# A change to a kernel

A Trainium2 kernel in raw Bass. Each change is traced through the code before it is run; then its result is given, and at the end why.

## The inputs

From the reference program:

~~~python
kernel_name = 'mk_seq_preln_d2_jaxref_r8_5db1d4'
~~~

The reference program's inputs, by name, type and shape:

~~~text
L0_attn_x: float32 [4, 512, 256]
L0_attn_Wq: float32 [256, 256]
L0_attn_bq: float32 [256]
L0_attn_Wkv: float32 [32, 256]
L0_attn_bkv: float32 [32]
L0_ffn_gate_w: float32 [2, 256]
L0_ffn_w_gate: float32 [2, 1024, 256]
L0_ffn_w_up: float32 [2, 1024, 256]
L0_ffn_w_down: float32 [2, 256, 1024]
L1_attn_W_xproj: float32 [48, 256]
L1_attn_W_dt: float32 [256, 32]
L1_attn_b_dt: float32 [256]
L1_attn_A_log: float32 [256, 8]
L1_attn_D_param: float32 [256]
L1_ffn_gate_w: float32 [64, 256]
L1_ffn_w_gate: float32 [64, 256, 176]
L1_ffn_w_up: float32 [64, 256, 176]
L1_ffn_w_down: float32 [64, 176, 256]
L1_ffn_sh_gate: float32 [352, 256]
L1_ffn_sh_up: float32 [352, 256]
L1_ffn_sh_down: float32 [256, 352]
~~~

## The kernel

This version passes the check below. Parts that the changes do not touch are left out, as marked.

~~~python
from contextlib import ExitStack
import concourse.bass as bass
from concourse import mybir
F32 = mybir.dt.float32
U32 = mybir.dt.uint32
I32 = mybir.dt.int32
ALU = mybir.AluOpType
ACT = mybir.ActivationFunctionType
AX = mybir.AxisListType.X
P = 128
B, L, D = 4, 512, 256
N = B * L
J = L // P
K = D // P
H, HD = 16, 16
QKV = D + 2 * HD
FF = 1024
HALF = FF // 512
S0 = J + 1
SLOTS = S0 * P
STEPS = S0 * HALF
NS = 8
R = D // 8
GROUP = 2
GROUPS = K * NS // GROUP
C_ON_VECTOR = (B - 2, B - 1)
E, CAP, TOPK, F1 = 64, 64, 6, 176
FC = F1 // 2
PAIRS = E // 2
RING = 8
RING_IN_BIG = 5
ROW_RING = 8
# ... lines 33 to 39 stand in the diff
LN = 3 * J + 3 + 3 * NEWTON
AT_DIFF, AT = J + 4, J + 9
RT_SEL, RT_DIFF, RT = 10, 11, 22
LOG1P = [0.999999995, -0.49999904, 0.33330004, -0.249545589, 0.196781173, -0.153118631, 0.106142647,
# ... lines 44 to 50 stand in the diff
    def __init__(self, slots):
        self.slots, self.k, self.wide = slots, 0, False
    def next(self, uses=1):
        k = self.k
        self.free_at = k - (0 if self.wide else 1)
        self.wide = uses > 1
        self.k += uses
        return k % self.slots, k
    def so_far(self):
        return self.k
def wait_from_one(eng, sem, count):
    if not isinstance(count, int) or count > 0:
        eng.wait_ge(sem, count)
def wait_apart(eng, passed, *waits):
    for sem, value in waits:
        wait_from_one(eng, sem, value)
    if any(not isinstance(v, int) for _, v in waits):
        eng.sem_inc(passed, 1)
def build(nc, x, wq_t, bq, wkv_t, bkv, gate0, wg0_t, wu0_t, wd0_t, wx_t, wdt_t, b_dt, a_log, d_par,
          gate1_t, wg1, wu1, wd1, shg_t, shu_t, shd_t, out):
    with ExitStack() as ctx:
        def sb(name, shape, dt=F32):
            return ctx.enter_context(nc.sbuf_tensor(name, shape, dt))
        def ps(name):
            return ctx.enter_context(nc.psum_tensor(name, [P, 512], F32))
        def sem(name):
            return ctx.enter_context(nc.semaphore(name))
        x_res = sb("x_res", [P, B * J, D])
        ident = sb("ident", [P, P])
        before_me = sb("before_me", [P, P])
        ones = sb("ones", [P, P])
        tok_local = sb("tok_local", [P, J])
# ... lines 83 to 89 stand in the diff
        big = sb("big", [P, 2 * K * 2 * FF + 2 * 8 * D])
        gu0 = big[:, 0:2 * K * 2 * FF].rearrange("p (e k g f) -> p e k g f", e=2, k=K, g=2)
        dn0 = big[:, 2 * K * 2 * FF:].rearrange("p (e c d) -> p e c d", e=2, c=8)
        front_sizes = dict(xn_f=J * D, front_t=K * S0 * P, xn_t=K * J * P, act_buf=4 * 512, mix=J * D, xs=S0 * D)
        front_area = sb("front_area", [P, sum(front_sizes.values())])
        in_front, start = {}, 0
        for name, size in front_sizes.items():
            in_front[name] = front_area[:, start:start + size]
# ... lines 98 to 100 left out
        for q in range(RING):
            area, n = (big, q) if q < RING_IN_BIG else (front_area, q - RING_IN_BIG)
# ... lines 103 to 132 left out
        xs = in_front["xs"].rearrange("p (s d) -> p s d", s=S0)
        sig = sb("sig", [P, 2, 512])
        xf = sb("xf", [P, J, XW])
        back_t = sb("back_t", [P, K, J, P])
        y_fm = back_t[:].rearrange("p k j t -> p k (j t)")
        x_dbl = sb("x_dbl", [R + 2 * NS, L])
        bc = sb("bc", [P, 2 * NS, L])
        sp_z = sb("sp_z", [P, K, L])
        hsh_t = sb("hsh_t", [P, 3, L])
# ... lines 142 to 148 stand in the diff
        hs = sb("hs", [P, 2, GROUP, L])
        y_half = sb("y_half", [P, L])
        sc = sb("sc", [P, J, E])
        sc66 = sb("sc66", [P, J, E + 2])
# ... lines 153 to 164 stand in the diff
            at[0] += n
            return area[:, at[0] - n:at[0]]
        ids_t = carve(E)
        xg = [carve(XW) for _ in range(ROW_RING)]
        xg_t = carve(2 * K * P).rearrange("p (s k t) -> p s k t", s=2, k=K)
# ... lines 170 to 188 stand in the diff
        w_ssm_loaded = sem("w_ssm_loaded")
        w_tail_loaded = sem("w_tail_loaded")
        pool_consts = sem("pool_consts")
        dve_consts = sem("dve_consts")
        a_ready = sem("a_ready")
        scratch_clear = sem("scratch_clear")
# ... lines 195 to 197 left out
        misc_moved = sem("misc_moved")
# ... lines 199 to 229 left out
        gate_steps = sem("gate_steps")
        gate_exp = sem("gate_exp")
        scores_copied = sem("scores_copied")
# ... lines 233 to 238 stand in the diff
        xg_loaded = [sem(f"xg_loaded{i}") for i in range(ROW_RING)]
        xg_turned = sem("xg_turned")
        xgt_ready = sem("xgt_ready")
        gu1_filled = sem("gu1_filled")
        tanh1_ready = sem("tanh1_ready")
        silu1_steps = sem("silu1_steps")
        h1_ready = sem("h1_ready")
        h1_turned = sem("h1_turned")
# ... lines 247 to 254 stand in the diff
                 ("B", "ssm_delta", 0), ("F", "ffn", 1),
                 ("B", "ssm", 0), ("A", "attn_qkv"),
                 ("F", "ffn", 2), ("B", "ssm", 1), ("B", "ssm_delta", 1), ("F", "ffn", 3), ("B", "ssm", 2),
                 ("A", "attn_score"), ("F", "ffn", 4), ("B", "ssm", 3), ("A", "attn_add"),
                 ("F", "ffn", 5), ("B", "ssm", 4), ("A", "route_gate"), ("F", "ffn", 6), ("B", "ssm", 5),
                 ("F", "ffn", 7), ("A", "route_slots"), ("B", "ssm", 6),
                 ("F", "ffn", 8), ("B", "ssm", 7), ("F", "ffn", 9),
                 ("B", "ssm_skip"), ("R", "rounds", 1), ("B", "ssm_out"), ("F", "ffn_tail"), ("B", "gates_in"),
                 ("R", "rounds", 2), ("B", "gates"), ("B", "places"), ("B", "shared", 0), ("L", "rounds", 0),
# ... lines 264 to 269 left out
        MISCS = dict(attn_qkv=J, route_slots=1, ssm_proj=1 + K, gates=1, shared_out=2)
# ... lines 271 to 274 left out
        def run(eng, stages, skips=()):
            def turn_of(batch, sides):
                for side, name, s in order:
                    if side not in sides:
                        continue
                    for ring, uses, mine in skips:
                        if name not in mine and in_stage(uses, name, s):
                            ring.next(uses[name])
                    if name in stages:
                        stages[name](batch + AHEAD[side], s)
            batches = {"A": range(B), "F": range(B), "B": range(B), "R": range(B - 1), "L": [B - 1],
                       "N": range(B)}
            for turn_no in range(-2, B):
                turn_of(turn_no, [side for side in AHEAD if turn_no + AHEAD[side] in batches[side]])
# ... lines 289 to 299 left out
        def _(sp):
            _, misc, _, _ = rings()
# ... lines 302 to 304 left out
            sp.dma_start(x_res[:, 0:J, :], xv[:, 0:J, :]).then_inc(x_loaded[0], 16)
            sp.dma_start(w_qkv[:, :, 0:D], wq_t.rearrange("(k p) n -> p k n", p=P)).then_inc(w_attn_loaded, 16)
            sp.dma_start(w_qkv[:, :, D:QKV], wkv_t.rearrange("(k p) n -> p k n", p=P)).then_inc(w_attn_loaded, 16)
            sp.dma_start(b_qkv[:, 0:D], row(bq, D)).then_inc(w_attn_loaded, 16)
            sp.dma_start(b_qkv[:, D:QKV], row(bkv, 2 * HD)).then_inc(w_attn_loaded, 16)
            sp.dma_start(g0_row[:].rearrange("p e d -> p (e d)"),
                         row(gate0.rearrange("e d -> (e d)"), 2 * D)).then_inc(w_attn_loaded, 16)
# ... lines 312 to 316 left out
            for b in range(1, B):
                sp.dma_start(x_res[:, b * J:(b + 1) * J, :], xv[:, b * J:(b + 1) * J, :]).then_inc(x_loaded[b], 16)
# ... lines 319 to 328 left out
            def ffn_load(b, _):
                wait_apart(sp, passed["sp"], (rows_sorted, (b + 1) * 16 * J))
                wait_apart(sp, passed["sp"], (x_after_ffn, b * J))
                sp.dma_start(xs, sorted_dram.rearrange("(s p) d -> p s d", p=P)).then_inc(sorted_loaded, 16)
            def ffn_out(b, _):
                wait_apart(sp, passed["sp"], (down_moved, (b + 1) * S0))
                wait_apart(sp, passed["sp"], (yt_loaded, b * 16 * J))
                sp.dma_start(ysorted_dram.rearrange("(s p) d -> p s d", p=P), xs).then_inc(ys_stored, 16)
            def ssm_proj(b, _):
                _, use = misc.next(1 + K)
                wait_apart(sp, passed["sp"], (misc_moved, use + 1))
                sp.dma_start(bc_dram, x_dbl[R:R + 2 * NS, :]).then_inc(bc_stored, 16)
                wait_apart(sp, passed["sp"], (bc_stored, (b + 1) * 16))
                wait_apart(sp, passed["sp"], (hc_ready, b * GROUPS))
                sp.dma_start(bc[:].rearrange("p n l -> p (n l)"),
                             bc_dram.rearrange("(o n) l -> o (n l)", o=1).broadcast_to([P, 2 * NS * L])
                             ).then_inc(bc_loaded, 16)
            def places(b, _):
# ... lines 347 to 357 stand in the diff
                elif isinstance(p, int) and p < RING:
                    sp.wait_ge(x_after_ffn, B * J)
                else:
                    wait_apart(sp, passed["sp"], (down1_filled, p - RING + 1))
# ... lines 362 to 364 left out
                                 ).then_inc(pair_loaded[q % RING], 16)
                sp.dma_start(dn1[q % RING], wd1.rearrange("(n e) (c p) d -> p n (e c) d", e=2, p=FC)[:, p, :, :]
                             ).then_inc(pair_loaded[q % RING], 16)
# ... lines 368 to 388 stand in the diff
            nc.gpsimd.affine_select(out=ident[:], in_=ident[:], compare_op=ALU.not_equal, fill=1.0, base=0,
                                    pattern=[[-1, P]], channel_multiplier=1).then_inc(pool_consts, 1)
            nc.gpsimd.affine_select(out=before_me[:], in_=ones[:], compare_op=ALU.is_gt, fill=0.0, base=0,
# ... lines 392 to 412 stand in the diff
                for j in range(J):
                    pool.indirect_dma_start(sorted_dram, bass.IndirectOffsetOnAxis(slot_new[:, j:j + 1], 0),
                                            xn_f[:, j, :], None).then_inc(rows_sorted, 16)
            def ffn_out(b, _):
                wait_apart(pool, passed["pool"], (slot_kept, (b + 1) * 2), (ys_stored, (b + 1) * 16))
                for j in range(J):
                    pool.indirect_dma_start(xs[:, j, :], None, ysorted_dram,
                                            bass.IndirectOffsetOnAxis(slot_idx[:, j:j + 1], 0)).then_inc(yt_loaded, 16)
            def ssm_delta(b, c):
                pool.wait_ge(z_steps, (b * K + c + 1) * ZS)
                tt(sp_z[:, c, :], delta[:, c, :], y_fm[:, c, :], ALU.mult).then_inc(du_ready, 1)
# ... lines 424 to 426 left out
            def ssm_skip(b, _):
                xn = xf[:, :, 0:D]
                tt(xn, xn, d_row[:].unsqueeze(1).broadcast_to([P, J, D]), ALU.mult).then_inc(skip_steps, 1)
                pool.wait_ge(skip_steps, b * 2 + 1)
                xb = x_res[:, bass.ds(b * J, J), :]
                tt(xb, xb, xn, ALU.add).then_inc(skip_steps, 1)
            def delta_b(b, g):
# ... lines 434 to 436 left out
                tt(hs[:, g % 2, :, :], sp_z[:, c, :].unsqueeze(1).broadcast_to([P, GROUP, L]), bc[:, n0:n0 + GROUP, :],
                   ALU.mult).then_inc(dbu_ready, 1)
            def ssm(b, g):
                if g + 1 < GROUPS:
                    delta_b(b, g + 1)
                if b not in C_ON_VECTOR:
                    pool.wait_ge(scanned, b * GROUPS + g + 1)
                    n0 = NS + g % (NS // GROUP) * GROUP
                    tt(hs[:, g % 2, :, :], hs[:, g % 2, :, :], bc[:, n0:n0 + GROUP, :], ALU.mult
                       ).then_inc(hc_ready, 1)
            def gates(b, _):
                wait_apart(pool, passed["pool"], (gate_steps, (b + 1) * GT))
                nc.gpsimd.tensor_copy(xf[:, :, D:XW], sc66[:, :, 0:E]).then_inc(scores_copied, 1)
            def fetch(p):
                pool.indirect_dma_start(xg[p % ROW_RING], None, table,
                                        bass.IndirectOffsetOnAxis(idx_get[:, p:p + 1], 0)
                                        ).then_inc(xg_loaded[p % ROW_RING], 16)
# ... lines 454 to 479 stand in the diff
            expert_of, gu_use, h_use = {}, {}, {}
            def transposes(blocks, *ready):
                slot, use = turn.next()
                wait_apart(pe, passed["pe"], (turn_moved, use - 1), *ready)
                for col, rows, width, src in blocks:
                    mm = pe.transpose(turn_ps[slot][0:width, col:col + rows], src, ident[0:rows, 0:rows])
                mm.then_inc(turn_filled, 1)
            def turn_tiles(src, tiles):
                for j0 in range(0, tiles, 2):
# ... lines 489 to 491 left out
            def attn_turn(b, _):
                if b == 0:
                    pe.wait_ge(pool_consts, 10)
                    pe.wait_ge(w_attn_loaded, 16 * 5)
                pe.wait_ge(ln_steps[0], (b + 1) * LN)
                turn_tiles(xn_f, J)
            def attn_qkv(b, _):
                for j in range(J):
                    _, use = misc.next()
                    wait_from_one(pe, misc_moved, use)
                    for k in range(K):
                        mm = pe.matmul(misc_ps[:, 0:QKV], xn_attn_t[:, k, j, :], w_qkv[:, k, :],
                                       start=(k == 0), stop=(k == K - 1))
                    mm.then_inc(misc_filled, 1)
            def route_slots(b, _):
                pe.wait_ge(route_steps, b * RT + RT_SEL)
                _, use = misc.next()
                wait_from_one(pe, misc_moved, use)
                pe.matmul(misc_ps[:, 0:J], before_me[:], rt[:, 6, 0:J], start=True, stop=True)
                pe.matmul(misc_ps[:, J:2 * J], ones[:], rt[:, 6, 0:J], start=True, stop=True).then_inc(misc_filled, 1)
            def ffn_in(b, _):
                if b == 0:
                    pe.wait_ge(w_ffn_loaded, 16 * 6)
                wait_apart(pe, passed["pe"], (route_steps, (b + 1) * RT))
# ... lines 516 to 519 left out
            def gate_up(b, s):
                j, half = s // HALF, s % HALF
                slot, use = gu.next()
                gu_use[s] = use
                wait_from_one(pe, gu_used, gu.free_at)
                for g, bank in ((0, gate_ps[slot]), (1, up_ps[slot])):
                    for k in range(K):
                        mm = pe.matmul(bank[:], xs_t[:, k, j, :],
                                       gu0[:, expert_of[j], k, g, half * 512:(half + 1) * 512],
                                       start=(k == 0), stop=(k == K - 1))
                mm.then_inc(gu_filled, 1)
# ... lines 531 to 534 left out
            def down(b, s):
                j, half = s // HALF, s % HALF
                pe.wait_ge(turn_moved, h_use[s] + 1)
                if half == 0:
                    wait_from_one(pe, down_moved, b * S0 + j)
                for c in range(4):
                    mm = pe.matmul(down_ps[:, 0:D], h0_t[:, s % 2, c * P:(c + 1) * P],
# ... lines 542 to 559 left out
            def ssm_proj(b, _):
                _, use = misc.next()
                pe.wait_ge(misc_moved, use)
                for k in range(K):
                    mm = pe.matmul(misc_ps[0:R + 2 * NS, :], w_x[:, k, :], y_fm[:, k, :],
# ... lines 565 to 580 left out
            def gates(b, _):
                _, use = misc.next()
                pe.wait_ge(misc_moved, use)
                for j in range(J):
                    for k in range(K):
                        mm = pe.matmul(misc_ps[:, j * E:(j + 1) * E], back_t[:, k, j, :], w_g1[:, k, :],
                                       start=(k == 0), stop=(k == K - 1))
                mm.then_inc(misc_filled, 1)
            def places(b, _):
                transposes([(j * P, P, E, marked[:, j, 0:E]) for j in range(J)], (top_steps, (b + 1) * TOP))
            def shared(b, m):
                rows = SH_ROWS[m]
                slot, use = gu.next(2 if m == 2 else 1)
                pe.wait_ge(gu_used, gu.free_at)
                for g, bank in ((0, gate_ps[slot]), (1, up_ps[slot])):
                    for k in range(K):
                        mm = pe.matmul(bank[0:rows, :], w_sh[:, k, g, m * P:m * P + rows], y_fm[:, k, :],
                                       start=(k == 0), stop=(k == K - 1))
                    if g == 1 or m == 2:
                        mm.then_inc(gu_filled, 1)
            def shared_out(b, _):
                pe.wait_ge(gu_used, gu.so_far())
                for j0 in range(0, J, 2):
                    _, use = misc.next()
                    pe.wait_ge(misc_moved, use)
                    for jj in range(2):
                        for m, rows in enumerate(SH_ROWS):
                            mm = pe.matmul(misc_ps[:, jj * D:(jj + 1) * D],
                                           hsh_t[0:rows, m, (j0 + jj) * P:(j0 + jj + 1) * P],
                                           w_shd[0:rows, m, :], start=(m == 0), stop=(m == 2))
                    mm.then_inc(misc_filled, 1)
            def tables(b, _):
                pe.wait_ge(ids_steps, 3)
# ... lines 614 to 618 left out
            def turn_rows(p, slot, count):
                pe.wait_ge(xg_loaded[slot], 16 * count)
                wait_from_one(pe, xgt_ready, p)
                for k in range(K):
                    mm = pe.transpose(turn_ps[0][:, k * P:(k + 1) * P], xg[slot][:, k * P:(k + 1) * P], ident[:])
                mm.then_inc(xg_turned, 1)
            def gate_up1(p, q, i):
                pe.wait_ge(pair_loaded[q % RING], 48 * (i * (ROW_RING // RING) + q // RING + 1))
                pe.wait_ge(xgt_ready, p + 1)
                wait_from_one(pe, h1_ready, p - 1)
                for k in range(K):
                    for e in range(2):
                        mm = pe.matmul(gate_ps[q % 2][e * CAP:(e + 1) * CAP, 0:FSH],
                                       xg_t[:, q % 2, k, e * CAP:(e + 1) * CAP], gu1[q % RING][:, e * K + k, :],
                                       start=(k == 0), stop=(k == K - 1))
                mm.then_inc(gu1_filled, 1)
            def turn_h1(p, par):
                pe.wait_ge(h1_ready, p + 1)
                wait_from_one(pe, h1t_ready, p)
                for c in range(2):
                    mm = pe.transpose(turn_ps[1][0:FC, c * P:(c + 1) * P], h1[:, par, c * FC:(c + 1) * FC], ident[:])
                mm.then_inc(h1_turned, 1)
            def down1(p, slot):
                par = slot % 2
                pe.wait_ge(h1t_ready, p + 1)
                wait_from_one(pe, yo_halves, 2 * (p - 1))
                for c in range(2):
                    for e in range(2):
                        mm = pe.matmul(y_ps[par][e * CAP:(e + 1) * CAP, 0:D],
                                       h1_t[:, par, c, e * CAP:(e + 1) * CAP], dn1[slot % RING][:, e * 2 + c, :],
                                       start=(c == 0), stop=(c == 1))
                mm.then_inc(down1_filled, 1)
            def pair(p, q, i):
                gate_up1(p, q, i)
                if not isinstance(p, int) or p + 1 < PAIRS:
                    turn_rows(p + 1, (q + 1) % ROW_RING, i + 1 if q + 1 < ROW_RING else i + 2)
                if not isinstance(p, int) or p >= 1:
                    turn_h1(p - 1, (q - 1) % 2)
                if not isinstance(p, int) or p >= 2:
                    down1(p - 2, (q - 2) % ROW_RING)
            turn_rows(0, 0, 1)
            run_pairs(pe, pair)
# ... lines 661 to 666 stand in the diff
            turn, misc, gu, _ = rings()
            def move_turned(out_ap, of_bank):
                slot, use = turn.next()
                act.wait_ge(turn_filled, use + 1)
                nc.scalar.copy(out_ap, of_bank(turn_ps[slot])).then_inc(turn_moved, 1)
            def move_tiles(dst, tiles):
                for j0 in range(0, tiles, 2):
                    w = min(2, tiles - j0)
                    move_turned(dst[:, :, j0:j0 + w, :],
# ... lines 676 to 686 left out
            def half_tanh(rows, uses):
                slot, use = gu.next(uses)
# ... lines 689 to 694 left out
            def move_y(b, j):
                act.wait_ge(down_filled, b * S0 + j + 1)
                nc.scalar.copy(xs[:, j, :], down_ps[:, 0:D]).then_inc(down_moved, 1)
# ... lines 698 to 711 left out
            def ssm_proj(b, _):
# ... lines 713 to 715 left out
                nc.scalar.copy(x_dbl[:], misc_ps[0:R + 2 * NS, :]).then_inc(misc_moved, 1)
            def ssm_exp(b, _):
                act.wait_ge(z_ready, (b + 1) * K)
                nc.scalar.activation(sp_e, sp_z[:], ACT.Abs).then_inc(sp_funcs, 1)
                act.wait_ge(sp_funcs, b * 2 + 1)
                nc.scalar.activation(sp_e, sp_e, ACT.Exp, scale=-1.0).then_inc(sp_funcs, 1)
            def ssm(b, g):
# ... lines 723 to 727 left out
                    act.wait_ge(dve_consts, 1)
                wait_from_one(act, scanned, b * GROUPS + max(g - 1, 0))
                for n in range(GROUP):
# ... lines 731 to 737 stand in the diff
                move_tiles(back_t, J)
            def gates(b, _):
                _, use = misc.next()
                act.wait_ge(misc_moved, use + 1)
                nc.scalar.activation(sc[:], sc[:], ACT.Exp).then_inc(gate_exp, 1)
            def places(b, _):
# ... lines 744 to 763 left out
            def pair(p, q, i):
                act.wait_ge(gu1_filled, p + 1)
                wait_from_one(act, h1_ready, p - 1)
                nc.scalar.activation(sig1[:, q % 2, :], gate_ps[q % 2][:, 0:F1], ACT.Tanh, scale=0.5
                                     ).then_inc(tanh1_ready, 1)
                if not isinstance(p, int) or p + 1 < PAIRS:
                    move_rows(p + 1, (q + 1) % 2)
                if not isinstance(p, int) or p >= 1:
                    move_h1(p - 1, (q - 1) % 2)
# ... lines 773 to 778 stand in the diff
            tt, ts, stt = nc.vector.tensor_tensor, nc.vector.tensor_scalar, nc.vector.scalar_tensor_tensor
            reduce, recip = nc.vector.tensor_reduce, nc.vector.reciprocal
            def wide(ap, n):
                return ap.unsqueeze(2).broadcast_to([P, ap.shape[1], n])
            def norm(n, b, dst):
                s, w, mv = ln_steps[n], ln_w[n], ln_mv[n]
                for j in range(J):
                    nc.vector.bn_stats(ln_st[n][:, j, :], x_res[:, b * J + j, :]).then_inc(s, 1)
                wait_apart(dve, passed["dve"], (s, b * LN + J))
# ... lines 788 to 790 left out
                ts(w[:, 0, :], mv[:, :, 1], EPS, None, ALU.add).then_inc(s, 1)
                dve.wait_ge(s, b * LN + 2 * J + 1)
                v, t, r = (w[:, row, :] for row in range(3))
                ts(t.bitcast(I32), v.bitcast(I32), 1, None, ALU.logical_shift_right).then_inc(s, 1)
                dve.wait_ge(s, b * LN + 2 * J + 2)
                ts(r.bitcast(I32), t.bitcast(I32), -1.0, float(HALF_EXPONENT), ALU.mult, ALU.add).then_inc(s, 1)
                for step in range(NEWTON):
                    dve.wait_ge(s, b * LN + 2 * J + 3 + 3 * step)
                    tt(t, r, r, ALU.mult).then_inc(s, 1)
                    dve.wait_ge(s, b * LN + 2 * J + 4 + 3 * step)
                    stt(out=t, in0=t, scalar=-0.5, in1=v, op0=ALU.mult, op1=ALU.mult).then_inc(s, 1)
                    dve.wait_ge(s, b * LN + 2 * J + 5 + 3 * step)
                    stt(out=r, in0=t, scalar=1.5, in1=r, op0=ALU.add, op1=ALU.mult).then_inc(s, 1)
                dve.wait_ge(s, b * LN + 2 * J + 3 + 3 * NEWTON)
                for j in range(J):
                    ts(dst[:, j, 0:D], x_res[:, b * J + j, :], mv[:, j, 0:1], r[:, j:j + 1],
                       ALU.subtract, ALU.mult).then_inc(s, 1)
            def attn_in(b, _):
                if b == 0:
                    dve.wait_ge(x_loaded[0], 16)
                    dve.wait_ge(pool_consts, 10)
                elif b == 1:
                    for loaded in x_loaded[1:]:
                        dve.wait_ge(loaded, 16)
                wait_from_one(dve, rows_sorted, b * 16 * J)
                norm(0, b, xn_f)
# ... lines 817 to 823 stand in the diff
                    tt(q_buf[:, j, :], misc_ps[:, 0:D], b_qkv[:, 0:D], ALU.add).then_inc(attn_steps, 1)
                    tt(kv[:, j, :], misc_ps[:, D:QKV], b_qkv[:, D:QKV], ALU.add).then_inc(misc_moved, 1)
                dve.wait_ge(misc_moved, use + 1)
            w4 = mix.rearrange("p j (h d) -> p j h d", h=H)
            score, best, diff, ex, den, rec, prob = (att_s[:, r, :] for r in range(7))
            def attn_score(b, _):
# ... lines 830 to 832 left out
                tt(w4, q4, k4, ALU.mult).then_inc(attn_steps, 1)
                dve.wait_ge(attn_steps, b * AT + J + 1)
                reduce(score, mix.rearrange("p j (h d) -> p (j h) d", h=H), AX, ALU.add).then_inc(attn_steps, 1)
                dve.wait_ge(attn_steps, b * AT + J + 2)
                reduce(best, score.unsqueeze(2), AX, ALU.max).then_inc(attn_steps, 1)
                dve.wait_ge(attn_steps, b * AT + J + 3)
                tt(diff, score, best, ALU.subtract).then_inc(attn_steps, 1)
            def attn_add(b, _):
                v4 = kv[:, :, HD:2 * HD].unsqueeze(2).broadcast_to([P, J, H, HD])
                dve.wait_ge(attn_exp, b + 1)
                reduce(den, ex.unsqueeze(2), AX, ALU.add).then_inc(attn_steps, 1)
# ... lines 844 to 846 left out
                tt(prob, ex, rec, ALU.mult).then_inc(attn_steps, 1)
                dve.wait_ge(attn_steps, b * AT + J + 7)
                tt(w4, v4, prob.rearrange("p (j h) -> p j h", j=J).unsqueeze(3).broadcast_to([P, J, H, HD]),
                   ALU.mult).then_inc(attn_steps, 1)
                dve.wait_ge(attn_steps, b * AT + J + 8)
                xb = x_res[:, bass.ds(b * J, J), :]
                tt(xb, xb, mix, ALU.add).then_inc(attn_steps, 1)
                wait_apart(dve, passed["dve"], (attn_steps, (b + 1) * AT))
            def route_gate(b, _):
# ... lines 856 to 867 left out
                tt(rt[:, 6, 0:J], lg[:, :, 1], lg[:, :, 0], ALU.is_gt).then_inc(s, 1)
                dve.wait_ge(s, b * RT + 9)
                tt(rt[:, 2, :].rearrange("p (j e) -> p j e", e=2), lg, wide(best, 2), ALU.subtract).then_inc(s, 1)
            def route_slots(b, _):
# ... lines 872 to 874 left out
                reduce(rt[:, 4, 0:J], ex, AX, ALU.add).then_inc(s, 1)
# ... lines 876 to 879 left out
                tt(rt[:, 5, J:2 * J], rt[:, 4, J:2 * J], rt[:, 5, 0:J], ALU.mult).then_inc(s, 1)
                _, use = misc.next()
                dve.wait_ge(misc_filled, use + 1)
                nc.vector.tensor_copy(rt[:, 7, :], misc_ps[:, 0:2 * J]).then_inc(misc_moved, 1)
                dve.wait_ge(misc_moved, use + 1)
                nc.vector.tensor_tensor_scan(rt[:, 8, 0:J], ones[:, 0:J], rt[:, 7, J:2 * J], 0.0,
                                             ALU.mult, ALU.add).then_inc(s, 1)
                tt(rt[:, 9, 0:J], rt[:, 7, 0:J], rt[:, 7, J:2 * J], ALU.subtract).then_inc(s, 1)
# ... lines 888 to 895 left out
            def silu(rows, dst, uses):
                slot, use = gu.next(uses)
# ... lines 898 to 914 left out
            def ffn_out(b, _):
# ... lines 916 to 925 left out
            def ssm_proj(b, _):
# ... lines 927 to 936 left out
            def ssm_delta(b, c):
# ... lines 938 to 945 left out
                stt(out=d, in0=sp_z[:, c, :], scalar=0.0, in1=d, op0=ALU.max, op1=ALU.add).then_inc(s, 1)
            def ssm(b, g):
                flat = "p n l -> p (n l)"
# ... lines 949 to 951 left out
                nc.vector.tensor_tensor_scan(buf.rearrange(flat), d_a[:, g % 2, :, :].rearrange(flat),
                                             buf.rearrange(flat), 0.0, ALU.mult, ALU.add).then_inc(scanned, 1)
                if b in C_ON_VECTOR:
                    n0 = NS + g % (NS // GROUP) * GROUP
                    dve.wait_ge(scanned, b * GROUPS + g + 1)
                    tt(buf, buf, bc[:, n0:n0 + GROUP, :], ALU.mult).then_inc(hc_ready, 1)
# ... lines 958 to 960 left out
            def add_up(b, g):
                c, quarter = g // (NS // GROUP), g % (NS // GROUP)
                dve.wait_ge(hc_ready, b * GROUPS + g + 1)
                if quarter == 0:
                    tt(y_fm[:, c, :], hs[:, g % 2, 0, :], hs[:, g % 2, 1, :], ALU.add).then_inc(group_summed, 1)
                else:
                    dve.wait_ge(group_summed, b * GROUPS + g)
                    tt(y_half[:], hs[:, g % 2, 0, :], hs[:, g % 2, 1, :], ALU.add).then_inc(sum_steps, 1)
                    dve.wait_ge(sum_steps, b * (GROUPS - K) + g - c)
                    tt(y_fm[:, c, :], y_fm[:, c, :], y_half[:], ALU.add).then_inc(group_summed, 1)
# ... lines 971 to 973 left out
            def ssm_out(b, _):
# ... lines 975 to 977 left out
                xb = x_res[:, bass.ds(b * J, J), :]
                tt(xb, xb, y_tok, ALU.add).then_inc(x_after_ssm, 1)
                wait_apart(dve, passed["dve"], (x_after_ssm, b + 1))
            def gates_in(b, _):
                norm(3, b, xf)
            def gates(b, _):
# ... lines 984 to 989 left out
                tt(sc[:], lg, wide(sc_s[:, 0, :], E), ALU.subtract).then_inc(misc_moved, 1)
                dve.wait_ge(gate_exp, b + 1)
                reduce(sc_s[:, 1, :], sc[:], AX, ALU.add).then_inc(s, 1)
# ... lines 993 to 996 left out
                tt(sc66[:, :, 0:E], sc[:], wide(sc_s[:, 2, :], E), ALU.mult).then_inc(s, 1)
                wait_apart(dve, passed["dve"], (s, (b + 1) * GT))
            def places(b, _):
# ... lines 1000 to 1004 left out
                dve.wait_ge(s, b * TOP + J)
                nc.vector.memset(top[:, :, TOPK:TOPK + 1], -1.0).then_inc(s, 1)
                nc.vector.memset(top[:, :, TOPK + 1:TOPK + 2], -2.0).then_inc(s, 1)
                wait_apart(dve, passed["dve"], (s, b * TOP + J + 2))
                for j in range(J):
# ... lines 1010 to 1017 stand in the diff
                if m == 0:
                    dve.wait_ge(turn_moved, values_turned[b])
                first, last = m * ROUNDS // 3, (m + 1) * ROUNDS // 3
                for r in range(first, last):
                    nc.vector.max(keep[:, 8 * r:8 * r + 8], work[:]).then_inc(s, 1)
                    dve.wait_ge(s, b * RD + 2 * r + 1)
                    nc.vector.match_replace(out=work[:], in_to_replace=keep[:, 8 * r:8 * r + 8], in_values=work[:],
                                            imm_value=0.0).then_inc(s, 1)
                    dve.wait_ge(s, b * RD + 2 * r + 2)
                if last == ROUNDS:
                    nc.vector.tensor_copy(work[:, 0:CAP], keep[:]).then_inc(s, 1)
                    dve.wait_ge(s, (b + 1) * RD)
            def shared(b, m):
                silu(SH_ROWS[m], hsh_t[0:SH_ROWS[m], m, :], 2 if m == 2 else 1)
            def shared_out(b, _):
# ... lines 1033 to 1073 stand in the diff
                s = sig1[:, par, :]
                dve.wait_ge(tanh1_ready, p + 1)
                stt(out=s, in0=s, scalar=1.0, in1=gate_ps[par][:, 0:F1], op0=ALU.add, op1=ALU.mult
                    ).then_inc(silu1_steps, 1)
                dve.wait_ge(silu1_steps, p + 1)
# ... lines 1079 to 1088 stand in the diff
    from concourse.bass_utils import run_bass_kernel_spmd
    def arr(name, *axes):
        a = np.asarray(inputs[name])
        return np.ascontiguousarray(a.transpose(axes) if axes else a)
    arrays = {
        "x": arr("L0_attn_x").reshape(N, D),
# ... lines 1095 to 1100 left out
        "b_dt": np.ascontiguousarray(arr("L1_attn_b_dt").reshape(K, P).T), "a_log": arr("L1_attn_A_log"), "d_par": arr("L1_attn_D_param"),
        "gate1_t": arr("L1_ffn_gate_w", 1, 0),
        "wg1": arr("L1_ffn_w_gate"), "wu1": arr("L1_ffn_w_up"), "wd1": arr("L1_ffn_w_down"),
        "shg_t": arr("L1_ffn_sh_gate", 1, 0), "shu_t": arr("L1_ffn_sh_up", 1, 0),
        "shd_t": arr("L1_ffn_sh_down", 1, 0),
    }
# ... lines 1107 to 1113 stand in the diff
~~~

## The check

Each version is built for the chip and then run in the instruction-level simulator with its race detector on. The run must end, and the outputs must be finite and agree with the reference within bounds. A version can fail by a data race, a semaphore race, a deadlock, NaN or inf, wrong values, a read of memory that it has not written, or a refusal by the build. The simulator fills memory that was never written with NaN and refuses most reads of bytes that still belong to an earlier tile.

## Change 1, to the kernel above

~~~diff
--- before.py
+++ after.py
@@ -33,7 +33,12 @@
 FSH = 2 * F1
 SH_ROWS = [128, 128, FSH - 256]
 XW = D + E
-ROWS = N + CAP
+EMPTY = E * CAP
+PER_TOKEN = 8
+TABLE_ROWS = N + EMPTY // PER_TOKEN
+PART_ROWS = PER_TOKEN * N + EMPTY
+YO_RING = 4
+TILES = B * J
 EPS = 1e-5
 HALF_EXPONENT = 0x5F3759DF
 NEWTON = 3
@@ -44,7 +49,7 @@
          -0.0570642008, 0.019907161, -0.00325637848]
 ZS = len(LOG1P) + 1
 GT = 4
-TOP = 2 * J + 3
+TOP = 2 * J + 6
 ROUNDS = CAP // 8
 RD = 2 * ROUNDS + 1
 class Ring:
@@ -83,7 +88,8 @@
         last_slot = sb("last_slot", [P, J])
         tok_value = sb("tok_value", [P, B * J])
         tile_thr = sb("tile_thr", [1, S0])
-        place_no = sb("place_no", [CAP, CAP])
+        slot_no = sb("slot_no", [E, CAP])
+        zeros = sb("zeros", [P, XW])
         w_qkv = sb("w_qkv", [P, K, QKV])
         b_qkv = sb("b_qkv", [P, QKV])
         g0_row = sb("g0_row", [P, 2, D])
@@ -142,7 +148,6 @@
         sp_e = hsh_t[:, 0:K, :]
         io_buf = sb("io_buf", [P, J * D])
         y_tok = io_buf[:].rearrange("p (j d) -> p j d", j=J)
-        o_sb = y_tok
         q_buf = y_tok
         delta = sb("delta", [P, K, L])
         d_a = sb("d_a", [P, 2, GROUP, L])
@@ -153,12 +158,14 @@
         sc_s = sb("sc_s", [P, 3, J])
         top = sb("top", [P, J, 8])
         marked = sb("marked", [P, J, E + 2])
+        chosen = sc
+        nth = y_half[:, 0:J * E].rearrange("p (j e) -> p j e", j=J)
         work = sb("work", [CAP, CAP + L])
         keep = sb("keep", [CAP, CAP])
         ids = sb("ids", [CAP, 2, CAP])
         ids_z = sb("ids_z", [CAP, CAP])
         idx_get = sb("idx_get", [P, PAIRS], U32)
-        idx_add = sb("idx_add", [CAP, E], U32)
+        idx_put = sb("idx_put", [P, PAIRS], U32)
         area = bc[:].rearrange("p n l -> p (n l)")
         at = [0]
         def carve(n):
@@ -170,19 +177,24 @@
         sig1 = carve(2 * F1).rearrange("p (s f) -> p s f", s=2)
         h1 = carve(2 * F1).rearrange("p (s f) -> p s f", s=2)
         h1_t = carve(4 * P)[0:FC, :].rearrange("p (s c t) -> p s c t", s=2, c=2)
-        yo = carve(2 * D).rearrange("p (s d) -> p s d", s=2)
-        clear = carve(XW)
+        yo = carve(YO_RING * D).rearrange("p (s d) -> p s d", s=YO_RING)
+        part_size = TOPK * D
+        parts = [mem[:, n * part_size:(n + 1) * part_size] for mem, count in ((big, 8), (front_area, 5), (area, 3))
+                 for n in range(count)]
         gate_ps = [ps("gate_ps0"), ps("gate_ps1")]
         up_ps = [ps("up_ps0"), ps("up_ps1")]
         turn_ps = [ps("turn_ps0"), ps("turn_ps1")]
         down_ps = ps("down_ps")
         misc_ps = ps("misc_ps")
         y_ps = [down_ps, misc_ps]
+        sum_ps = [bank[:, half * D:(half + 1) * D]
+                  for bank in (*gate_ps, *up_ps, *turn_ps, down_ps, misc_ps) for half in range(2)]
         sorted_dram = nc.dram_tensor("sorted_dram", (SLOTS, D), F32).ap()
         ysorted_dram = nc.dram_tensor("ysorted_dram", (SLOTS, D), F32).ap()
         bc_dram = nc.dram_tensor("bc_dram", (2 * NS, L), F32).ap()
-        table = nc.dram_tensor("table", (ROWS, XW), F32).ap()
-        odd_out = nc.dram_tensor("odd_out", (ROWS, D), F32).ap()
+        table = nc.dram_tensor("table", (TABLE_ROWS, XW), F32).ap()
+        part_rows = nc.dram_tensor("part_rows", (PART_ROWS, D), F32).ap()
+        part_of = part_rows[0:PER_TOKEN * N, :].rearrange("(i p r) d -> i p (r d)", p=P, r=PER_TOKEN)[:, :, D:D + part_size]
         x_loaded = [sem(f"x_loaded{b}") for b in range(B)]
         w_attn_loaded = sem("w_attn_loaded")
         w_ffn_loaded = sem("w_ffn_loaded")
@@ -233,6 +245,7 @@
         top_steps = sem("top_steps")
         round_steps = sem("round_steps")
         table_stored = sem("table_stored")
+        parts_clear = sem("parts_clear")
         out_stored = sem("out_stored")
         ids_steps = sem("ids_steps")
         pair_loaded = [sem(f"pair_loaded{i}") for i in range(RING)]
@@ -247,8 +260,10 @@
         h1t_ready = sem("h1t_ready")
         down1_filled = sem("down1_filled")
         yo_halves = sem("yo_halves")
-        rows_added = [sem("even_rows_added"), sem("odd_rows_added")]
-        sums_added = sem("sums_added")
+        rows_put = [sem(f"rows_put{i}") for i in range(YO_RING)]
+        part_loaded = [sem(f"part_loaded{i}") for i in range(TILES)]
+        parts_summed = sem("parts_summed")
+        out_ready = sem("out_ready")
         passed = {e: sem(f"passed_{e}") for e in ("sp", "pool", "pe", "dve")}
         order = [("F", "ffn_in"), ("B", "ssm_in"), ("R", "rounds", 0), ("A", "attn_in"), ("B", "ssm_proj"),
                  ("B", "ssm_exp"), ("F", "ffn", 0), ("A", "attn_turn"), ("L", "weights_ahead"),
@@ -347,11 +362,10 @@
                 wait_apart(sp, passed["sp"], (scores_copied, b + 1))
                 sp.dma_start(table[0:N, :].rearrange("(b j p) d -> p b j d", b=B, p=P)[:, b, :, :],
                              xf[:]).then_inc(table_stored, 16)
-            def shared_out(b, _):
-                _, use = misc.next(2)
-                wait_apart(sp, passed["sp"], (misc_moved, use + 2))
-                sp.dma_start(out[0:N, :].rearrange("(b j p) d -> p b j d", b=B, p=P)[:, b, :, :],
-                             o_sb).then_inc(out_stored, 16)
+            def ssm_exp(b, _):
+                for j in range(J):
+                    sp.dma_start(part_of[b * J + j].rearrange("p (r d) -> p r d", r=TOPK),
+                                 zeros[:, 0:D].unsqueeze(1).broadcast_to([P, TOPK, D])).then_inc(parts_clear, 16)
             def weights(p, q, i):
                 if isinstance(p, int) and p < RING_IN_BIG:
                     sp.wait_ge(down_filled, B * S0)
@@ -368,21 +382,22 @@
             def weights_ahead(b, _):
                 for q in range(RING):
                     weights(q, q, 0)
-            sp.wait_ge(scratch_clear, 64)
-            run(sp, dict(ffn_load=ffn_load, ffn_out=ffn_out, ssm_proj=ssm_proj, places=places, shared_out=shared_out,
+            sp.wait_ge(pool_consts, 10)
+            run(sp, dict(ffn_load=ffn_load, ffn_out=ffn_out, ssm_proj=ssm_proj, ssm_exp=ssm_exp, places=places,
                          weights_ahead=weights_ahead),
-                [(misc, MISCS, ("ssm_proj", "shared_out"))])
+                [(misc, MISCS, ("ssm_proj",))])
             with sp.Fori(1, PAIRS // RING) as i:
                 for q in range(RING):
                     weights(i * RING + q, q, i)
-            sp.wait_ge(out_stored, 16 * B)
-            for added in rows_added:
-                sp.wait_ge(added, 16 * PAIRS)
-            sp.wait_ge(sums_added, 16)
+            for put in rows_put:
+                sp.wait_ge(put, 16 * PAIRS // YO_RING)
+            for i in range(TILES):
+                sp.dma_start(parts[i], part_of[i]).then_inc(part_loaded[i], 16)
+            sp.wait_ge(out_stored, 16 * TILES)
         @block.gpsimd
         def _(pool):
             tt = nc.gpsimd.tensor_tensor
-            nc.gpsimd.memset(clear, 0.0).then_inc(pool_consts, 1)
+            nc.gpsimd.memset(zeros[:], 0.0).then_inc(pool_consts, 1)
             nc.gpsimd.memset(ones[:], 1.0).then_inc(pool_consts, 1)
             nc.gpsimd.memset(ident[:], 0.0).then_inc(pool_consts, 1)
             pool.wait_ge(pool_consts, 3)
@@ -392,21 +407,18 @@
                                     pattern=[[1, P]], channel_multiplier=-1).then_inc(pool_consts, 1)
             for dst, pattern, base, mult in ((tok_local[:], [[P, J]], 0, 1),
                                              (last_slot[:], [[-P, J]], SLOTS - 1, -1),
-                                             (tok_value[:], [[-P, B * J]], N, -1),
+                                             (tok_value[:], [[-PER_TOKEN * L, B], [TOPK - PER_TOKEN * P, J]],
+                                              PER_TOKEN * N, -PER_TOKEN),
                                              (tile_thr[:], [[-P, S0]], L, 0),
-                                             (place_no[:], [[1, CAP]], 0, 0)):
+                                             (slot_no[:], [[1, CAP]], 0, CAP)):
                 nc.gpsimd.iota(dst, pattern, base=base, channel_multiplier=mult,
                                allow_small_or_imprecise_dtypes=True).then_inc(pool_consts, 1)
             pool.dma_start(sorted_dram.rearrange("(s p) d -> p s d", p=P),
-                           clear[:, 0:D].unsqueeze(1).broadcast_to([P, S0, D])).then_inc(scratch_clear, 16)
-            pool.dma_start(table[N:ROWS, :], clear[0:CAP, :]).then_inc(scratch_clear, 16)
-            pool.dma_start(out[N:ROWS, :], clear[0:CAP, 0:D]).then_inc(scratch_clear, 16)
-            pool.wait_ge(x_loaded[0], 16)
-            pool.wait_ge(w_attn_loaded, 16 * 5)
-            pool.dma_start(odd_out.rearrange("(a p) d -> p a d", p=CAP),
-                           clear[0:CAP, 0:D].unsqueeze(1).broadcast_to([CAP, ROWS // CAP, D])
+                           zeros[:, 0:D].unsqueeze(1).broadcast_to([P, S0, D])).then_inc(scratch_clear, 16)
+            empty_rows = table[N:TABLE_ROWS, :].rearrange("(a p) d -> p a d", p=P)
+            pool.dma_start(empty_rows, zeros[:].unsqueeze(1).broadcast_to(empty_rows.shape)
                            ).then_inc(scratch_clear, 16)
-            pool.wait_ge(scratch_clear, 64)
+            pool.wait_ge(scratch_clear, 32)
             def route_slots(b, _):
                 wait_apart(pool, passed["pool"], (ln_steps[1], (b + 1) * LN), (route_steps, (b + 1) * RT),
                            (sorted_loaded, b * 16))
@@ -454,26 +466,17 @@
             def tables(b, _):
                 pool.wait_ge(ids_steps, 6)
                 pool.wait_ge(table_stored, 16 * B)
+                pool.wait_ge(parts_clear, 16 * TILES)
                 for p in range(ROW_RING):
                     fetch(p)
             run(pool, dict(route_slots=route_slots, ffn_out=ffn_out, ssm_delta=ssm_delta, ssm=ssm, ssm_skip=ssm_skip, gates=gates,
                            tables=tables))
-            pool.wait_ge(out_stored, 16 * B)
             for p in range(PAIRS):
                 pool.wait_ge(yo_halves, 2 * (p + 1))
-                for e in range(2):
-                    wait_from_one(pool, rows_added[e], 16 * p)
-                    pool.indirect_dma_start((out, odd_out)[e],
-                                            bass.IndirectOffsetOnAxis(idx_add[:, 2 * p + e:2 * p + e + 1], 0),
-                                            yo[e * CAP:(e + 1) * CAP, p % 2, :], None, compute_op=ALU.add
-                                            ).then_inc(rows_added[e], 16)
+                pool.indirect_dma_start(part_rows, bass.IndirectOffsetOnAxis(idx_put[:, p:p + 1], 0),
+                                        yo[:, p % YO_RING, :], None).then_inc(rows_put[p % YO_RING], 16)
                 if p + ROW_RING < PAIRS:
                     fetch(p + ROW_RING)
-            pool.wait_ge(rows_added[0], 16 * PAIRS)
-            pool.wait_ge(rows_added[1], 16 * PAIRS)
-            pool.dma_start(out[0:N, :].rearrange("(p r) d -> p (r d)", p=P),
-                           odd_out[0:N, :].rearrange("(p r) d -> p (r d)", p=P), accum_op=ALU.add, max_dma_last_dim=8192
-                           ).then_inc(sums_added, 16)
         @block.tensor
         def _(pe):
             turn, misc, gu, _ = rings()
@@ -661,6 +664,12 @@
             turn_h1(PAIRS - 1, (PAIRS - 1) % 2)
             down1(PAIRS - 2, (PAIRS - 2) % ROW_RING)
             down1(PAIRS - 1, (PAIRS - 1) % ROW_RING)
+            for i in range(TILES):
+                pe.wait_ge(part_loaded[i], 16)
+                for k in range(TOPK):
+                    mm = pe.matmul(sum_ps[i], ident[:], parts[i][:, k * D:(k + 1) * D],
+                                   start=(k == 0), stop=(k == TOPK - 1))
+                mm.then_inc(parts_summed, 1)
         @block.scalar
         def _(act):
             act.preload_act_table_set("exp_and_others")
@@ -731,7 +740,6 @@
                     nc.scalar.activation(d_a[:, g % 2, n, 1:L], delta[:, c, 1:L], ACT.Exp,
                                          scale=a_col[:, c, n0 + n:n0 + n + 1]).then_inc(da_ready, 1)
             def ssm_out(b, _):
-                wait_from_one(act, out_stored, b * 16)
                 for j0 in range(0, J, 2):
                     move_turned(y_tok[:, j0:j0 + 2, :], lambda bank: bank[:].rearrange("p (j d) -> p j d", j=2))
             def gates_in(b, _):
@@ -773,6 +781,9 @@
             move_rows(0, 0)
             run_pairs(act, pair)
             move_h1(PAIRS - 1, (PAIRS - 1) % 2)
+            for i in range(TILES):
+                act.wait_ge(out_ready, i + 1)
+                act.dma_start(out[i * P:(i + 1) * P, :], x_res[:, i, :]).then_inc(out_stored, 16)
         @block.vector
         def _(dve):
             turn, misc, gu, silu_ring = rings()
@@ -817,7 +828,6 @@
             def attn_qkv(b, _):
                 if b == 0:
                     dve.wait_ge(w_attn_loaded, 16 * 5)
-                wait_from_one(dve, out_stored, (b - 2) * 16)
                 for j in range(J):
                     _, use = misc.next()
                     dve.wait_ge(misc_filled, use + 1)
@@ -1010,8 +1020,16 @@
                     nc.vector.match_replace(out=marked[:, j, :], in_to_replace=top[:, j, :], in_values=sc66[:, j, :],
                                             imm_value=-3.0).then_inc(s, 1)
                 dve.wait_ge(s, b * TOP + 2 * J + 2)
-                stt(out=marked[:, :, 0:E], in0=marked[:, :, 0:E], scalar=-3.0,
-                    in1=wide(tok_value[:, bass.ds(b * J, J)], E), op0=ALU.is_equal, op1=ALU.mult).then_inc(s, 1)
+                ts(chosen[:], marked[:, :, 0:E], -3.0, None, ALU.is_equal).then_inc(s, 1)
+                dve.wait_ge(s, b * TOP + 2 * J + 3)
+                flat = chosen[:].rearrange("p j e -> p (j e)")
+                nc.vector.tensor_tensor_scan(nth.rearrange("p j e -> p (j e)"), flat, flat, 0.0, ALU.add, ALU.max
+                                             ).then_inc(s, 1)
+                dve.wait_ge(s, b * TOP + 2 * J + 4)
+                stt(out=nth, in0=nth, scalar=-1.0, in1=wide(tok_value[:, bass.ds(b * J, J)], E),
+                    op0=ALU.mult, op1=ALU.add).then_inc(s, 1)
+                dve.wait_ge(s, b * TOP + 2 * J + 5)
+                tt(marked[:, :, 0:E], nth, chosen[:], ALU.mult).then_inc(s, 1)
             values_turned = {}
             def rounds(b, m):
                 s = round_steps
@@ -1033,41 +1051,41 @@
                 for j0 in range(0, J, 2):
                     _, use = misc.next()
                     dve.wait_ge(misc_filled, use + 1)
-                    tt(o_sb[:, j0:j0 + 2, :], x_res[:, bass.ds(b * J + j0, 2), :],
-                       misc_ps[:].rearrange("p (j d) -> p j d", j=2), ALU.add).then_inc(misc_moved, 1)
+                    xb = x_res[:, bass.ds(b * J + j0, 2), :]
+                    tt(xb, xb, misc_ps[:].rearrange("p (j d) -> p j d", j=2), ALU.add).then_inc(misc_moved, 1)
             nc.vector.memset(d_a[:], 0.0).then_inc(dve_consts, 1)
             nc.vector.memset(work[:], 0.0).then_inc(dve_consts, 1)
             nc.vector.memset(sc66[:, :, E:E + 1], -1.0).then_inc(dve_consts, 1)
             nc.vector.memset(sc66[:, :, E + 1:E + 2], -2.0).then_inc(dve_consts, 1)
             def tables(b, _):
-                stt(out=ids_z[:], in0=keep[:], scalar=0.0, in1=place_no[:], op0=ALU.is_equal, op1=ALU.mult
+                stt(out=ids_z[:], in0=keep[:], scalar=0.0, in1=slot_no[:], op0=ALU.is_equal, op1=ALU.mult
                     ).then_inc(ids_steps, 1)
                 dve.wait_ge(ids_steps, 1)
                 for half in range(2):
-                    stt(out=ids[:, half, :], in0=ids_z[:], scalar=float(N), in1=keep[:], op0=ALU.add, op1=ALU.subtract
+                    stt(out=ids[:, half, :], in0=ids_z[:], scalar=float(PER_TOKEN * N), in1=keep[:], op0=ALU.add, op1=ALU.subtract
                         ).then_inc(ids_steps, 1)
                 turn.next()
                 dve.wait_ge(turn_moved, turn.so_far())
                 by_pair = ids_t.rearrange("p (n e) -> p n e", e=2)
                 for e in range(2):
                     rows = slice(e * CAP, (e + 1) * CAP)
-                    nc.vector.tensor_copy(idx_get[rows, :], by_pair[rows, :, e]).then_inc(ids_steps, 1)
-                nc.vector.tensor_copy(idx_add[:], ids_t[0:CAP, :]).then_inc(ids_steps, 1)
+                    nc.vector.tensor_copy(idx_put[rows, :], by_pair[rows, :, e]).then_inc(ids_steps, 1)
+                dve.wait_ge(ids_steps, 5)
+                ts(idx_get[:], idx_put[:], 3, None, ALU.logical_shift_right).then_inc(ids_steps, 1)
             run(dve, dict(attn_in=attn_in, attn_qkv=attn_qkv, attn_score=attn_score, attn_add=attn_add,
                           route_gate=route_gate, route_slots=route_slots, ffn_in=ffn_in, ffn=ffn, ffn_out=ffn_out,
                           ssm_norm=ssm_norm, ssm_proj=ssm_proj, ssm_delta=ssm_delta, ssm=ssm, ssm_skip=ssm_skip,
                           ssm_out=ssm_out, gates_in=gates_in, gates=gates, places=places, shared=shared,
                           shared_out=shared_out, rounds=rounds, tables=tables),
                 [(turn, TURNS, ("ssm_out", "tables"))])
-            def weigh(p, slot):
-                par = slot % 2
+            def weigh(p, slot, before):
+                par, at_yo = slot % 2, slot % YO_RING
                 dve.wait_ge(down1_filled, p + 1)
-                for added in rows_added:
-                    wait_from_one(dve, added, 16 * (p - 1))
+                wait_from_one(dve, rows_put[at_yo], 16 * before)
                 for e in range(2):
                     rows = slice(e * CAP, (e + 1) * CAP)
                     col = D + e + 2 * p
-                    ts(yo[rows, par, :], y_ps[par][rows, 0:D], xg[slot][rows, bass.ds(col, 1)], None,
+                    ts(yo[rows, at_yo, :], y_ps[par][rows, 0:D], xg[slot][rows, bass.ds(col, 1)], None,
                        ALU.mult).then_inc(yo_halves, 1)
             def pair(p, q, i):
                 par = q % 2
@@ -1079,10 +1097,14 @@
                 stt(out=h1[:, par, :], in0=s, scalar=0.5, in1=gate_ps[par][:, F1:FSH], op0=ALU.mult, op1=ALU.mult
                     ).then_inc(h1_ready, 1)
                 if not isinstance(p, int) or p >= 2:
-                    weigh(p - 2, (q - 2) % ROW_RING)
+                    slot = (q - 2) % ROW_RING
+                    weigh(p - 2, slot, (i if q >= 2 else i - 1) * (ROW_RING // YO_RING) + slot // YO_RING)
             run_pairs(dve, pair)
-            weigh(PAIRS - 2, (PAIRS - 2) % ROW_RING)
-            weigh(PAIRS - 1, (PAIRS - 1) % ROW_RING)
+            for p in (PAIRS - 2, PAIRS - 1):
+                weigh(p, p % ROW_RING, p // YO_RING)
+            for i in range(TILES):
+                dve.wait_ge(parts_summed, i + 1)
+                tt(x_res[:, i, :], x_res[:, i, :], sum_ps[i], ALU.add).then_inc(out_ready, 1)
 def kernel(**inputs):
     import numpy as np
     import concourse.bacc as bacc
@@ -1107,7 +1129,7 @@
     nc = bacc.Bacc("TRN2", target_bir_lowering=False, num_devices=1)
     args = [nc.dram_tensor(f"in_{n}", a.shape, mybir.dt.from_np(a.dtype), kind="ExternalInput").ap()
             for n, a in arrays.items()]
-    args.append(nc.dram_tensor("out_rows", (ROWS, D), F32, kind="ExternalOutput").ap())
+    args.append(nc.dram_tensor("out_rows", (N, D), F32, kind="ExternalOutput").ap())
     build(nc, *args)
     r = run_bass_kernel_spmd(nc, [{f"in_{n}": a for n, a in arrays.items()}], core_ids=[0])
-    return r.results[0]["out_rows"][0:N].reshape(B, L, D)
+    return r.results[0]["out_rows"].reshape(B, L, D)
~~~

### Trace

1. Hunks, in order.
- Constants: EMPTY=4096, TABLE_ROWS=2560, PART_ROWS=20480, YO_RING=4, TILES=16, TOP=14.
- Buffers: `slot_no`, `zeros`, `chosen` (on `sc`), `nth` (on `y_half`), `idx_put`, `yo` with four slots, `parts` (on `big`, `front_area`, `area`), `sum_ps` (halves of all eight banks). `o_sb` and `clear` go.
- DRAM: smaller `table`, and `part_rows` with its view `part_of`; `odd_out` goes.
- Semaphores: `parts_clear`, `rows_put[4]`, `part_loaded[16]`, `parts_summed`, `out_ready`.
- SP: clears parts in `ssm_exp`, and at the end loads parts.
- Pool: iotas, one plain scatter per pair.
- PE: tail of identity matmuls.
- ACT: output DMAs; the `out_stored` wait goes.
- DVE: `places`, `shared_out` into `x_res`, `tables`, `weigh`, tail of adds.

2. Numbering. `tok_value` is 16384 - 8p - 4096b - 1018j, that is 8N - 8t + 6j for token t = 512b + 128j + p. The scan `ALU.add, ALU.max` over `flat` counts choices across j, so in tile j it reads 6j+1 to 6j+6 at chosen places. `nth * -1 + tok_value` gives 8N - 8t - k with k in 1..6. The smallest, at t=2047 and k=6, is 2, still positive for the rounds. `tables` turns it back into 8t + k. The columns `D:D+part_size` of `part_of` are rows 1..6 of each eight, which agrees.

3. Do empty places stay in bounds? `keep` = 0 gives 16384 + 64e + c, at most 20479, below 20480. Shifted by 3 that is 2559, below 2560. `empty_rows` zeroes rows 2048..2559, 4 by 128. All put indices within one scatter are distinct.

4. Counts in `places`: 4 maxes, 2 memsets, 4 match_replaces, then `ts`, scan, `stt`, `tt` make 14 = TOP, and the waits 2J+3, 2J+4, 2J+5 follow each step. `ids_steps`: 1 + 2 + 2 = 5, waited before the shift, which makes 6, the Pool's wait. The shift has U32 operands, and shifts act on raw bits.

5. Are `sc` and `y_half` free when borrowed? In `gates`, `sc66` is computed from `sc` and waited to (b+1)*GT before `places`; `gate_exp` was waited too. `y_half` is last read by the add that increments `group_summed`; DVE's `ssm_out` for the same batch consumes that sum before `places`. Its next writer is DVE's `add_up` of the following batch, behind `rounds`, whose `turn_moved` wait comes after the transposes that need all 14 top steps. Closed.

6. Removed waits. `out_stored` protected `o_sb`, which shared `io_buf` with `y_tok` and `q_buf`. `shared_out` no longer writes there. ACT's `ssm_out` copies follow `turn_filled`, hence the scan sums, which DVE issues after `attn_score` waited for its product. The next `q_buf` write follows `wait_apart(... (x_after_ssm, b + 1))`. SP's old scratch wait: `ffn_load` needs `rows_sorted`, issued after Pool's `pool.wait_ge(scratch_clear, 32)`, and two DMAs make 32. The zero clears on SP follow `pool_consts` at 10: 3 memsets, 2 selects, 5 iotas.

7. Clears before puts: 4 batches of 4 DMAs make 256 = 16 * TILES, and Pool waits for that before fetching. The `misc` ring on SP: `shared_out` leaves `mine`, so the skip advances it by its 2 uses.

8. `yo` slots. Pair p=0: slot 0, before=0, no wait. p=4: before=1, wait 16. Within the loop at i=1, q=0: weigh(6), slot 6, before = 0*2 + 1 = 1 = 6//4. At i=1, q=5: weigh(11), slot 3, before 2 = 11//4. Last, p=31: before 7, wait 112. Each `rows_put` semaphore has one put in flight, because the put p+4 waits for its weigh. SP's final wait is 128, eight puts of 16.

9. Part buffers. `big` is 8192 + 4096 = 12288 = 8 * 1536. `front_area` is 1024+1280+1024+2048+1024+1280 = 7680 = 5 * 1536. In `area` three parts take 0..4607, over `ids_t`, `xg`, `xg_t`, `sig1`, `h1` and the start of `h1_t`; the carvings end at 64+2560+512+704+704+512+1024 = 6080, inside 8192. Could a load overwrite live data? SP issues after all puts, which follow weigh(31), which follows `down1_filled` 32 and so all PE reads. Closed by `sp.wait_ge(put, 16 * PAIRS // YO_RING)`.

10. The tail on PSUM. The list `for bank in (...) for half in range(2)` has the bank outermost: `sum_ps[0]` and `sum_ps[1]` are both halves of `gate_ps0`, `sum_ps[2]` and `[3]` of `gate_ps1`, up to `[14]` and `[15]` of `misc_ps`. A bank is 2 KiB, 512 fp32, and each half is 256 columns on all four quadrants. Does the start flag of tile 1 spoil tile 0? It clears only bits, and tile 0's group is finished, so the data stays.

11. Does anything keep DVE's read of tile 0 apart from PE's writes of tile 1? PE for i=0 runs six matmuls, increments `parts_summed` to 1, then for i=1 waits only `pe.wait_ge(part_loaded[i], 16)` and writes columns 256..511 of `gate_ps0`. DVE at `dve.wait_ge(parts_summed, i + 1)` passes at 1 and reads columns 0..255 of `gate_ps0`. No PE wait names `out_ready`. The loads are issued back to back, so `part_loaded[1]` does not depend on DVE's add. The Trainium skill's PSUM page says that two engines on the same bank and quadrant collide even at disjoint columns, with an error and wrong reads. The two accesses are unordered, at i = 0, 2, ..., 14.

12. Middle trip: i=1 to 2 moves to another bank, so DVE reading `gate_ps0` beside PE in `gate_ps1` is fine. Only even i collide. The unchanged code keeps the rule: `down1` waits `yo_halves`, and DVE's read of `gate_ps` waits `tanh1_ready`, though ACT only reads there.

13. Remaining: `x_res[:, i, :]` goes to `out` rows i*128+p after `out_ready`; SP waits `out_stored` 256. The add has one PSUM input, which is legal. The SBUF sum cannot be formed; growth is about 1 KiB.

14. Weighing: numbering, capacity, semaphores and buffer reuse hold. The fault found is the tail's PE write against DVE's read in one bank with no order. The expected result is a PSUM bank conflict reported as a race, first between tile 1's matmuls and tile 0's add. The remaining doubt is whether the race check works by bank or by bytes.

Verdict before the run: it fails with a data race (chance of passing: 22 in 100).

### Result

The version failed with a data race.

~~~text
PsumBankConflict: PSUM bank conflict (core 0): DVE READ(gate_ps0) and the earlier PE WRITE(gate_ps0) both use PSUM bank 0, partitions 0-31, and nothing orders them: the earlier instruction is PE instruction #1245 and engine DVE is only synchronized with PE instructions through #1239.
Prior Instruction I-4734 :  PE Matmult out=[dt.float32@gate_ps0_set+256:[[512, 128], [1, 256]]] in=[dt.float32@big_set+2816:[[12288, 128], [1, 256]], dt.float32@ident_set:[[128, 128], [1, 128]]] start_tensor_calc=False stop_tensor_calc=True tile_size=(128, 128) tile_position=(0, 0)  update:S[parts_summed]++1
Current Instruction I-7874 : DVE TensorTensor wait:S[parts_summed]>=1 out=[dt.float32@x_res_set:[[4096, 128], [1, 256]]] in=[dt.float32@x_res_set:[[4096, 128], [1, 256]], dt.float32@gate_ps0_set:[[512, 128], [1, 256]]] op=AluOpType.add  update:S[out_ready]++1
~~~

## Trying a fix

Step 11 found it: PE #1245 is a matmul of tile 1 writing `gate_ps0` from column 256, while DVE's add, waiting `parts_summed` at 1, reads columns 0 to 255. A repair must hold each odd tile's matmuls until the preceding add has incremented `out_ready`; even tiles open fresh banks.

~~~diff
--- before.py
+++ after.py
@@ -667,4 +667,6 @@
             for i in range(TILES):
                 pe.wait_ge(part_loaded[i], 16)
+                if i % 2:
+                    pe.wait_ge(out_ready, i)
                 for k in range(TOPK):
                     mm = pe.matmul(sum_ps[i], ident[:], parts[i][:, k * D:(k + 1) * D],
~~~

Odd tile i waits for `out_ready` at i, so the add of tile i - 1 has finished reading the shared bank. That add needs only `parts_summed` at i, already given, so no cycle arises. An even tile starts a bank that no earlier tail add reads. No space or count changes. The remaining risk is a fault in the numbering or the buffer reuse that this race stopped from showing; the trace's arithmetic makes that unlikely. Chance of passing: 86 in 100.

The patched version passed the check.

The run confirms that with this order the bank conflict is gone and no hidden fault shows; the patched version was not run on a chip. The patch cures the fault. "A repair must hold each odd tile's matmuls" is too strong: `sum_ps` with `half` as the outer loop, and a wait for `out_ready` at i - 7 from tile 8, would also order each bank.

## Why change 1 failed

The rule is from the message and the Trainium skill's PSUM page alike: two engines need ordering by bank and quadrant, even at disjoint columns. Before the change no such tail existed: the last sums were added by DMA in DRAM, and in the loop over pairs the PSUM results of `down1` were guarded by PE's waits on `yo_halves`.

By the skill page, a TensorE write overlapping a VectorE read in one bank and quadrant raises `PSUM_COLLISION` and the colliding reads mostly return wrong data, so on a chip the sums could come out wrong where the two overlap in time; this was not run on a chip.

The trace in hindsight. Step 11 decided it, after step 10 set out the bank layout. Recounting finds two slips, neither of which changes the verdict. Step 1 calls `table` smaller, but it grows from N + CAP = 2112 rows to 2560. Step 9 counts 704 each for `sig1` and `h1`, but `carve(2 * F1)` is 352, so the carvings end at 5376 rather than 6080, and the three parts in `area` cover all of `h1_t` and also slot 0 of `yo` (4352 to 4607); SP's wait for all the puts still makes that reuse safe. The result settles the doubt left in step 14: for two engines in PSUM the checker works by bank and partitions, not by bytes. Step 4's four maxes and step 5's closing of `sc` and `y_half` rest partly on left-out lines, but the patched version keeps those parts and passed. The trace named no second fault, and the run showed none.

To carry over. When a change packs several PSUM results into one bank, check that a semaphore orders the accesses of any two engines that meet in one quadrant of it, such as a read of one result and TensorE's write of another, since disjoint columns do not separate them.
